# A change to a kernel

A Trainium2 kernel in Tile. Each change is traced through the code before it is run; then its result is given, and at the end why.

## The inputs

The reference program's inputs, by name, type and shape:

~~~text
x: float32 [2, 512, 64, 32]
L0_conv_Wq: float32 [576, 512]
L0_conv_Wk: float32 [576, 512]
L0_conv_Wv: float32 [512, 512]
L0_conv_Wout: float32 [512, 512]
L0_conv_bout: float32 [512]
L1_attn_Wqkv: float32 [512, 1536]
L1_attn_Wout: float32 [512, 512]
L1_attn_bout: float32 [512]
L1_attn_conv_w: float32 [8, 1, 33, 1]
L1_ffn_qidx: int32 [512, 512]
L1_ffn_scales: float32 [4096]
L1_ffn_W: float32 [512, 512]
~~~

## The kernel

This version passes the check below. Parts that the changes do not touch are left out, as marked.

~~~python
from contextlib import ExitStack
import numpy as np
import concourse.bass as bass
import concourse.tile as tile
from concourse import bass_isa, mybir
from concourse._compat import with_exitstack
from concourse.masks import make_identity
F32 = mybir.dt.float32
I32 = mybir.dt.int32
AF = mybir.ActivationFunctionType
ALU = mybir.AluOpType
AX = mybir.AxisListType
P = 128
B, C, H, W = 2, 512, 64, 32
S = H * W
KC = C // P
HEADS, D = 8, 64
NPAIR = HEADS // 2
TB = 512
NTB = S // TB
NST = S // P
# ... lines 22 to 49 left out
):
    nc = tc.nc
    dram = ctx.enter_context(tc.tile_pool(name="dram", bufs=1, space=bass.MemoryType.DRAM))
    const = ctx.enter_context(tc.tile_pool(name="const", bufs=1))
# ... lines 54 to 60 left out
    mean_w = const.tile([P, P], F32, name="mean_w")
    nc.vector.memset(mean_w, 1.0 / C)
    eps = const.tile([P, 1], F32, name="eps")
# ... lines 64 to 66 left out
    b1_sb = const.tile([P, KC], F32, name="b1_sb")
# ... lines 68 to 115 left out
    def layer_norm(pool, xb, name):
        mean = ms_bank(f"mean_{name}")
        for k in range(KC):
            nc.tensor.matmul(mean, lhsT=mean_w, rhs=xb[:, k, :], start=k == 0, stop=k == KC - 1)
        xn = pool.tile([P, KC, TB], F32, tag="xn", name=f"xn_{name}", bufs=2)
        for k in range(KC):
            nc.vector.tensor_tensor(xn[:, k, :], xb[:, k, :], mean, ALU.subtract)
        var = ms_bank(f"var_{name}")
        for k in range(KC):
            sq = pool.tile([P, TB], F32, tag="sq", name=f"sq_{name}_{k}", bufs=2)
            nc.scalar.activation(sq, xn[:, k, :], AF.Square)
            nc.tensor.matmul(var, lhsT=mean_w, rhs=sq, start=k == 0, stop=k == KC - 1)
        rstd = pool.tile([P, TB], F32, tag="rstd", name=f"rstd_{name}", bufs=2)
        nc.scalar.activation(rstd, var, AF.Sqrt, bias=eps, scale=1.0)
# ... lines 130 to 134 left out
        pp = sc_bank(f"pp_{name}")
# ... lines 136 to 174 left out
    with ExitStack() as a_ctx:
# ... lines 176 to 178 left out
        kvpool = a_ctx.enter_context(tc.tile_pool(name="kv0", bufs=1))
        ppool = a_ctx.enter_context(tc.tile_pool(name="p0", bufs=2))
        lnpool = a_ctx.enter_context(tc.tile_pool(name="ln0", bufs=2))
# ... lines 182 to 184 left out
                xb = xpool.tile([P, KC, TB], F32, tag="xb", name=f"x0_{b}_{t}")
# ... lines 186 to 202 left out
        for b in range(B):
# ... lines 204 to 241 left out
            for t in range(NTB):
# ... lines 243 to 246 left out
                xn = layer_norm(lnpool, xb, f"0_{b}_{t}")
# ... lines 248 to 266 left out
    with ExitStack() as b_ctx:
        with tc.tile_pool(name="bandrow", bufs=1) as brow:
# ... lines 269 to 367 left out
        def product(lhsT, rhs, name):
# ... lines 369 to 429 left out
    for b in range(B):
# ... lines 431 to 436 left out
        with ExitStack() as c_ctx:
            w1 = c_ctx.enter_context(tc.tile_pool(name=f"w1_{b}", bufs=2))
            kvpool = c_ctx.enter_context(tc.tile_pool(name=f"kv1_{b}", bufs=1))
            ppool = c_ctx.enter_context(tc.tile_pool(name=f"p1_{b}", bufs=2))
            for hp in range(NPAIR):
# ... lines 442 to 498 left out
                def second1(i, p):
# ... lines 500 to 506 left out
                    for t in range(2):
                        st = 2 * i + t
                        name = f"1_{b}_{hp}_{st}"
                        acc = ms_bank(f"acc_{name}")
# ... lines 511 to 545 left out
        with ExitStack() as d_ctx:
            w2 = d_ctx.enter_context(tc.tile_pool(name=f"w2_{b}", bufs=1))
            xpool = d_ctx.enter_context(tc.tile_pool(name=f"xb1_{b}", bufs=3))
            lnpool = d_ctx.enter_context(tc.tile_pool(name=f"ln1_{b}", bufs=2))
            wo1_sb = w2.tile([P, NPAIR, C], F32, name=f"wo1_sb{b}")
            nc.sync.dma_start(wo1_sb, chunked(wo1))
            for t in range(NTB):
                toks = slice(t * TB, (t + 1) * TB)
                xb = xpool.tile([P, KC, TB], F32, tag="xb", name=f"x1_{b}_{t}")
                nc.sync.dma_start(xb, chunked(x1_d[b])[:, :, toks])
                residual_projection(wo1_sb, b1_sb, qos, t, xb, f"1_{b}_{t}")
                xn = layer_norm(lnpool, xb, f"1_{b}_{t}")
# ... lines 558 to 568 left out
Q = P // 4
# ... lines 570 to 578 left out
REST = object()
# ... lines 580 to 613 left out
):
    nc = tc.nc
    dram = ctx.enter_context(tc.tile_pool(name="dram1", bufs=1, space=bass.MemoryType.DRAM))
    const = ctx.enter_context(tc.tile_pool(name="const1", bufs=1))
# ... lines 618 to 621 left out
    apool = ctx.enter_context(tc.tile_pool(name="a1", bufs=2))
    lpool = ctx.enter_context(tc.tile_pool(name="l1", bufs=1))
    both = ExitStack()
    xpool = both.enter_context(tc.tile_pool(name="x1", bufs=NTB))
    kvpool = both.enter_context(tc.tile_pool(name="kv1", bufs=2))
# ... lines 627 to 644 left out
    def bank(name):
        return ps.tile([P, 512], F32, tag="pp", name=name)
# ... lines 647 to 659 left out
    def block_of(pool, tag, name):
        return pool.tile([P, KC, TB], F32, tag=tag, name=name)
    def row_of(name):
        return apool.tile([P, TB], F32, tag="rinv", name=name, bufs=3)
    mean_w = const.tile([P, P], F32, name="mean_w1")
# ... lines 665 to 667 left out
    eps = const.tile([P, 1], F32, name="eps1")
# ... lines 669 to 703 left out
    def drain(gen):
        for _ in gen:
            pass
    def gap(n=1):
        for _ in range(n):
# ... lines 709 to 730 left out
        tiles = []
# ... lines 732 to 787 left out
    class Heads0:
# ... lines 789 to 878 left out
        def products(self, tp, part, after):
            name = f"{self.name}_{tp}"
            def product(to, m, start=True):
# ... lines 882 to 888 left out
            def other(m):
# ... lines 890 to 930 left out
        def values_of_two(self, tp, part, after):
            name = f"v_{self.name}_{tp}"
            def product(to, m, start=True):
# ... lines 934 to 943 left out
            def other(m):
# ... lines 945 to 985 left out
        def units(self, xbs, parts, after=None, ready=None):
# ... lines 987 to 1011 left out
            else:
# ... lines 1013 to 1022 left out
                for tp in self.order:
                    then = parts[1 - tp] if tp == self.order[0] else after
                    steps = self.products(tp, parts[tp], None if self.couple else then)
                    if self.coupled and self.next and tp != self.order[0]:
                        steps = (step for step in steps if step is not REST)
# ... lines 1028 to 1093 left out
    def residual_units(b, t, xb, oTs, wo_sb, bias, name):
        toks = slice(t * TB, (t + 1) * TB)
        for m in range(KC):
            yp = bank(f"yp_{name}_{m}")
            for k in range(NPAIR):
                nc.tensor.matmul(
                    yp,
                    lhsT=wo_sb[:, k, m * P : (m + 1) * P],
                    rhs=oTs[k][:, toks],
                    start=k == 0,
                    stop=k == NPAIR - 1,
                )
            nc.vector.scalar_tensor_tensor(
                xb[:, m, :], yp, bias[:, m : m + 1], xb[:, m, :], ALU.add, ALU.add
            )
            yield
    def deviation(name):
        return apool.tile([P, TB], F32, tag="rstd", name=f"rstd_{name}", bufs=1)
    def statistics(xb, xn, part, name, squares, row, apart=False, back_to_exp=False):
        nc.vector.tensor_tensor(part, xb[:, :2, :], xb[:, 2:, :], ALU.add)
        nc.vector.tensor_tensor(part[:, 0, :], part[:, 0, :], part[:, 1, :], ALU.add)
        yield
        mean = bank(f"mean_{name}")
        nc.tensor.matmul(mean, lhsT=mean_w, rhs=part[:, 0, :], start=True, stop=True)
        nc.vector.tensor_tensor(xn, xb, mean.unsqueeze(1).to_broadcast([P, KC, TB]), ALU.subtract)
        yield
        sq, *others = squares()
        nc.scalar.activation(sq, xn[:, :2, :], AF.Square)
        n = 2 // len(others)
        for i, other in enumerate(others):
            nc.scalar.activation(other, xn[:, 2 + i * n : 2 + (i + 1) * n, :], AF.Square)
        if apart:
            yield
        for i, other in enumerate(others):
            to = sq[:, i * n : (i + 1) * n, :]
            nc.vector.tensor_tensor(to, to, other, ALU.add)
        nc.vector.tensor_tensor(sq[:, 0, :], sq[:, 0, :], sq[:, 1, :], ALU.add)
        yield
        var = bank(f"var_{name}")
        nc.tensor.matmul(var, lhsT=mean_w, rhs=sq[:, 0, :], start=True, stop=True)
        rstd = row()
        nc.scalar.activation(rstd, var, AF.Sqrt, bias=eps, scale=1.0)
        if back_to_exp:
            nc.scalar.activation(table, eps, AF.Exp)
        yield rstd
    def out0_units(b, t, xb, oTs):
        yield from residual_units(b, t, xb, oTs, wo_sb, b0_sb, f"f0_{b}_{t}")
        nc.gpsimd.dma_start(chunked(x1_d[b])[:, :, t * TB : (t + 1) * TB], xb)
    def norm0_steps(b, t, xb, xn, part, apart=False, halves=False):
        toks = slice(t * TB, (t + 1) * TB)
        name = f"n0_{b}_{t}"
        squares = lambda: (xb[:, :2, :], xb[:, 2:, :])
        for rstd in statistics(xb, xn, part, name, squares, lambda: deviation(name), apart, halves):
            yield
        wide = rstd.unsqueeze(1).to_broadcast([P, 2, TB])
        nc.vector.reciprocal(rstd, rstd)
        if halves:
            yield
        nc.gpsimd.tensor_tensor(xn[:, 2:, :], xn[:, 2:, :], wide, ALU.mult)
        nc.vector.tensor_tensor(xn[:, :2, :], xn[:, :2, :], wide, ALU.mult)
        nc.gpsimd.dma_start(chunked(xh_d[b])[:, :, toks], xn)
        yield
    def finish0_units(b, oTs, others, outs_done):
        def later_steps(steps, n):
            for _ in range(n):
                soon.append(lambda: next(steps, None))
        def load(t):
            xb = block_of(lpool, "xr", f"xr_f0_{b}_{t}")
            nc.sync.dma_start(xb, chunked(x[b])[:, :, t * TB : (t + 1) * TB])
            return xb
        def few(n):
            made = 0
            while made < n and (got := next(others, others)) is not others:
                if got is not GAP and got is not REST:
                    made += 1
                    yield
        xb = load(0)
        yield REST
        for t in range(NTB):
            yield from out0_units(b, t, xb, oTs)
            outs_done.append(t)
            xn = block_of(lpool, "xn", f"xn_f0_{b}_{t}")
            steps = norm0_steps(b, t, xb, xn, xn[:, :2, :], True, True)
            later_steps(steps, 1)
            yield REST
            for i, n in enumerate(FEW[t]):
                need_soon()
                next(steps)
                yield
                if i and t + 1 < NTB:
                    xb = load(t + 1)
                later_steps(steps, 2)
                yield from few(n)
                yield REST
        yield from few(99)
    def attention0(hd, filler, needed, n, before):
        steps = [(t, c) for t in range(NTB) for c in range(NST)]
        av, acc, first, late = None, None, None, None
        def scores(t, c):
# ... lines 1193 to 1205 left out
            nc.scalar.activation(p, sc, AF.Exp, scale=D**-0.5)
            return p
        def add(step, p):
            nonlocal acc, first
            t, c = step
            if c == 0:
                first = p
                acc = apool.tile([P, 2, TB], F32, tag="acc", name=f"acc_{hd.name}_{t}")
            else:
                nc.vector.tensor_tensor(acc, first if c == 1 else acc, p, ALU.add)
        def values(step, pp, its_acc):
# ... lines 1217 to 1220 left out
            for r in range(2):
                keys = slice(r * D, (r + 1) * D)
                for h in range(2):
                    half = slice(h * D, (h + 1) * D)
                    nc.tensor.matmul(
                        av[r][half, :], lhsT=hd.v[keys, c, half], rhs=pp[keys, h, :],
                        start=c == 0, stop=c == NST - 1,
                    )
            if c == NST - 1:
# ... lines 1230 to 1233 left out
        def sums(t, acc):
            rs = bank(f"rs_{hd.name}_{t}")
            sums_of(rs, acc)
            nc.scalar.copy(acc[:, 0, :LM], rs[:, :LM])
        def inverse(t, acc):
            o, few = hd.q[:, t * TB : (t + 1) * TB], acc[:, 0, :LM]
            nc.vector.reciprocal(few, few)
            rinv = row_of(f"rinv_{hd.name}_{t}")
# ... lines 1242 to 1249 left out
        for i in range(0, len(steps), GROUP):
            group = [(step, scores(*step)) for step in steps[i : i + GROUP]]
# ... lines 1252 to 1258 left out
            pending = [(step, p, acc) for step, p in group]
# ... lines 1260 to 1263 left out
            if burst:
                advance(filler, len(steps), True)
            if summed:
                inverse(*summed)
            if soon and not burst:
                soon.pop(0)()
            elif not burst and i // GROUP in table:
                advance(ffn_map)
        while needed in filler:
# ... lines 1273 to 1278 left out
    def table_rows(k, sc_sb, to, qi, qf, hits):
# ... lines 1280 to 1288 left out
        for i, level in enumerate(NF4):
# ... lines 1290 to 1297 left out
    def first_rows():
        sc_sb = load_scales()
        wl = block_of(lpool, "xn", "wl_f")
        tmp = block_of(lpool, "xr", "tmp_f")
        hits = block_of(lpool, "wo", "hits_f")
        for k in range(EARLY):
            yield from table_rows(
# ... lines 1305 to 1309 left out
    def feed_forward_map():
        sc_sb = load_scales()
        wl = block_of(lpool, "xn", "wl_f2")
        nc.sync.dma_start(wl[:, :EARLY, :], wl_d)
        tmp = block_of(lpool, "xr", "tmp_f2")
        for k in range(EARLY, KC):
            yield from table_rows(
                k, sc_sb, wl[:, k, :], tmp[:, 3, :].bitcast(I32), tmp[:, 0, :], [tmp[:, i, :] for i in (1, 2)]
            )
        wff_sb = block_of(lpool, "xr", "wff_f")
# ... lines 1320 to 1323 left out
        for m in range(KC):
# ... lines 1325 to 1329 left out
            row = row_of(f"mT_{m}")
            nc.scalar.copy(row, mp)
            nc.sync.dma_start(mT_d[:, m, :], row)
            yield
    def load_wo(w, name):
        wo_sb = block_of(lpool, "wo", name)
        nc.sync.dma_start(wo_sb, chunked(w))
        return wo_sb
    def start_scale():
        m2 = small.tile([P, 2], F32, name="m2")
        for j, s in enumerate((rsum, csum)):
# ... lines 1341 to 1344 left out
        nc.vector.reciprocal(zs[:, :1], zs[:, :1])
        nc.vector.tensor_scalar(zs[:, 1:], zs[:, :1], CUBE, None, ALU.mult)
    def write_bands():
        rows = block_of(lpool, "xn", "rows1").rearrange("p k n -> p (k n)")
# ... lines 1349 to 1353 left out
    class Combined:
        def __init__(self, x0, x1, room):
            self.x0, self.x1, self.room = x0, x1, room
        def sums(self):
# ... lines 1358 to 1361 left out
            def call(m, out, a, b):
                def run():
                    nc.vector.tensor_tensor(out, a, b, ALU.subtract)
# ... lines 1365 to 1372 left out
    class Pair:
# ... lines 1374 to 1376 left out
        def load_w(self, j, w=None):
            if w is None:
# ... lines 1379 to 1386 left out
        def combine_w(self):
# ... lines 1388 to 1390 left out
            def room(name):
                return row_of(f"{name}_{self.name}").rearrange("p (k n) -> p k n", k=4)
            def call(m, out, a, b, op=ALU.subtract):
# ... lines 1394 to 1418 left out
        def stored(self, j, part, tokens, toks, scale=True):
# ... lines 1420 to 1425 left out
            def most():
                nc.vector.tensor_reduce(
                    self.big[:, j, part : part + 1], tokens, AX.X, ALU.max, apply_absolute_value=True
                )
            scaled = [lambda: self.scaled(j)] if scale and toks.stop == S else []
# ... lines 1431 to 1450 left out
        def attend(self):
# ... lines 1452 to 1469 left out
            def calls(h):
                two = slice(2 * h, 2 * h + 2)
                x_h = X[h][:, :, :LM]
                def norm():
                    nc.vector.tensor_reduce(rs[:, two], x_h, AX.X, ALU.add)
                    nc.vector.reciprocal(rs[:, two], rs[:, two])
                def scale():
                    nc.vector.tensor_tensor(
                        x_h, x_h, rs[:, two].unsqueeze(2).to_broadcast([P, 2, LM]), ALU.mult
# ... lines 1479 to 1483 left out
                return norm, scale, sums
# ... lines 1485 to 1505 left out
        def prefetch_k(self):
            self.k = kvpool.tile([P, S], F32, tag="v", name=f"k2_{self.name}")
# ... lines 1508 to 1510 left out
        def prefetch_v(self):
            self.v = kvpool.tile([P, NST, P], F32, tag="v", name=f"v_{self.name}")
# ... lines 1513 to 1517 left out
        def attn3_begin(self):
            acc = zpool.tile([P, 2, 2, LM + 1], F32, tag="Q", name=f"acc3_{self.name}")
            acc = acc.rearrange("p h a b -> p (h a b)")[:, :1024]
            self.acc3 = acc.rearrange("p (h n) -> p h n", h=2)
# ... lines 1522 to 1543 left out
        def attn3_values(self, s):
            for j in range(2):
                c = 2 * s + j
                for h in range(2):
                    half = slice(h * D, (h + 1) * D)
                    nc.tensor.matmul(
                        self.av3[half, :LM],
                        lhsT=self.v[:, c, half],
                        rhs=self.p3[s][:, h, j * LM : (j + 1) * LM],
                        start=c == 0,
                        stop=c == NST - 1,
                    )
        def attn3(self):
            self.attn3_begin()
            for s in range(NST // 2 + 1):
                if s:
                    self.attn3_values(s - 1)
                if s < NST // 2:
# ... lines 1562 to 1564 left out
        def landmarks_values(self):
# ... lines 1566 to 1578 left out
            nc.vector.reciprocal(rinv[:, :LM], rinv[:, :LM])
# ... lines 1580 to 1597 left out
        def start_values(self):
            src = [self.Y[:, :, h * D : (h + 1) * D] for h in range(2)]
            wide = row_of(f"wide_{self.name}")[:, :LM]
            self.product_transposed(wide, src, self.X, "y0")
            yield
            tp = self.into_rows(wide, bank(f"tp_y0_{self.name}"))
# ... lines 1604 to 1606 left out
        def convolution(self, o):
            self.o = o
            for t in range(NTB):
                toks = slice(t * TB, (t + 1) * TB)
                cv = bank(f"cv_{self.name}_{t}")
                near = [c for c in range(4 * t - 1, 4 * t + 5) if 0 <= c < NST]
                for c in near:
                    at = c * P - HALO - t * TB
                    lo, hi = max(0, -at), min(BAND, TB - at)
                    for h in range(2):
                        half = slice(h * D, (h + 1) * D)
                        nc.tensor.matmul(
                            cv[half, at + lo : at + hi],
                            lhsT=self.v[:, c, half],
# ... lines 1621 to 1625 left out
                if o is not None:
                    nc.scalar.copy(o[:, toks], cv)
                else:
                    row = row_of(f"o_{self.name}_{t}")
                    nc.scalar.copy(row, cv)
                    nc.sync.dma_start(o_d[self.b, self.hp][:, toks], row)
# ... lines 1632 to 1653 left out
        def product_transposed(self, wide, src, X, name):
# ... lines 1655 to 1661 left out
            nc.scalar.copy(wide, wp[:, :LM])
        def into_rows(self, wide, tp):
            for t in range(2):
                nc.tensor.transpose(tp[:, t * P : (t + 1) * P], wide[:, t * P : (t + 1) * P], ident)
# ... lines 1666 to 1670 left out
        def pinv(self, chunk, last):
            def product(dst, lhsT, rhs, t):
# ... lines 1673 to 1676 left out
            def square(X, name):
# ... lines 1678 to 1680 left out
                product(blocks[1], X, X[:, :, P:], 1)
                product(blocks[0], X, X, 0)
                return blocks
            def less(out, scale, m, pr):
                nc.vector.scalar_tensor_tensor(out, m, scale, pr, ALU.mult, ALU.subtract)
            def less_in_blocks(out, scale, m, pr):
                for t in range(2):
                    cols = slice(t * P, LM + D)
                    less(out[:, t, cols], scale, m[:, t, cols], pr[t])
            M, R = self.M, self.R
# ... lines 1691 to 1704 left out
            wide = R[1][:, 0, :LM]
            for i, scale in enumerate((7.0 * CUBE, 15.0 * CUBE**2, 13.0 * CUBE**3)):
                self.product_transposed(wide, src, M, f"{i}")
                last(2 * i)
                tp = self.into_rows(wide, bank(f"tp_{i}_{self.name}"))
                dst = self.u if i == 2 else R[0][:, :, i * P : (i + 1) * P]
                for h in range(2):
                    half = slice(h * D, (h + 1) * D)
                    src[h] = dst[:, :, half]
                    less(src[h], scale, M[h][:, :, LM:], tp[:, :, half])
                last(2 * i + 1)
        def attn1_scores(self, t, j):
# ... lines 1717 to 1720 left out
            for h, sc in enumerate(scs):
# ... lines 1722 to 1726 left out
            for h, sc in enumerate(scs):
                nc.scalar.activation(p[:, h, :], sc, AF.Exp, scale=D**-0.5)
        def attn1_add(self, t):
            acc = self.acc1[t] = apool.tile([P, 2, 512], F32, tag="acc", name=f"acc1_{self.name}_{t}")
            nc.vector.tensor_tensor(acc, self.p1[t, 0], self.p1[t, 1], ALU.add)
        def attn1_values(self, t):
            av = self.av1[t] = side_bank(1, f"av1_{self.name}_{t}")
            for j in range(2):
                for h in range(2):
                    half = slice(h * D, (h + 1) * D)
                    nc.tensor.matmul(
                        av[half, :], lhsT=self.u[:, j, half], rhs=self.p1[t, j][:, h, :],
# ... lines 1739 to 1744 left out
        def attn1_inverse(self, t):
            few = self.acc1[t][:, 0, :LM]
            nc.vector.reciprocal(few, few)
            self.rinv1 = row_of(f"rinv1_{self.name}_{t}")
# ... lines 1749 to 1753 left out
    class Couple(Pair):
        def __init__(self, b, hp):
            self.b, self.hp, self.name = b, hp, f"v_{b}_{hp}"
        def begin(self):
            self.w = {1 - j: pairs[self.b][self.hp + j].load_w(2) for j in range(2)}
        def operands(self, w, x):
            parts = [slice(j * P, (j + 1) * P) for j in range(TB // P)]
            return [(part, [(x[:, k, part], w[:, k, :]) for k in range(2)]) for part in parts]
        def begin_landmarks(self, parts):
            pass
        def bounds(self):
            pass
        def stored(self, j, part, tokens, toks):
            nc.sync.dma_start(v_d[self.b, self.hp + 1 - j][:, toks], tokens)
            return [lambda: None]
    class Finish1:
        def __init__(self, b, t, os, xb, xn, t_by_t=False):
            self.b, self.t, self.os, self.xb, self.xn = b, t, os, xb, xn
            self.name = f"g_{b}_{t}"
            toks = slice(t * TB, (t + 1) * TB)
            if t_by_t:
                nc.gpsimd.dma_start(xb, chunked(x1_d[b])[:, :, toks])
                return
# ... lines 1777 to 1793 stand in the diff
            yield from gap(2)
            next(steps)
            yield
            next(steps)
            yield GAP
            next(steps)
            yield from gap(2)
            next(steps)
            yield
        def map_units(self, bank_of, parts=1):
            def rest(m, fp, cols):
                xb, toks = self.xb, slice(self.t * TB + cols.start, self.t * TB + cols.stop)
                y = row_of(f"y_{self.name}_{m}_{cols.start}")[:, cols]
                nc.vector.tensor_tensor(y, fp[:, cols], self.rstd[:, cols], ALU.mult)
                nc.vector.tensor_tensor(xb[:, m, cols], y, xb[:, m, cols], ALU.add)
                nc.sync.dma_start(chunked(out[self.b])[:, m, toks], xb[:, m, cols])
            last = None
            for m in range(KC):
                fp = bank_of(m, f"fp_{self.name}_{m}")
                n = TB // (parts if m == KC - 1 else 1)
                for lo in range(0, TB, n):
                    cols = slice(lo, lo + n)
                    for k in range(KC):
                        nc.tensor.matmul(
                            fp[:, cols], lhsT=mT[:, k, m * P : (m + 1) * P], rhs=self.xn[:, k, cols],
                            start=k == 0, stop=k == KC - 1,
                        )
                    if last is not None:
                        rest(*last)
                    last = m, fp, cols
# ... lines 1824 to 1842 stand in the diff
        hd.next = nxt
    made, plain = {}, lambda n: heads[n].plain
    def parts_for(n):
        if n not in made:
            made[n] = [tokens_of(todo[n][0], n, xbs, tp) for tp in range(2)]
            before = [m for m in made if m < n and todo[m][0] == todo[n][0]]
            if before:
                tp = heads[n].order[0]
                made[n][tp] = made[before[-1]][tp]
        return made[n]
    def units_of(n, ready=None):
        after = parts_for(1)[0] if n == 0 else None
        return heads[n].units(xbs, None if plain(n) else parts_for(n), after, ready)
    loaded, ffn_map = [], [first_rows()]
    cur = heads[0]
    cur.w, cur.we = w0_first, we0_first
    drain(units_of(0))
    oTs, end = [], None
    for n, (b, hp) in enumerate(todo[:-1]):
        nb, nhp = todo[n + 1]
        if nb != b:
# ... lines 1864 to 1867 left out
        if n == NPAIR:
            outs_done = []
            units = finish0_units(b - 1, last_oTs, units_of(n + 1, lambda: len(outs_done) == NTB), outs_done)
            next(units)
        else:
            units = units_of(n + 1)
        if n == NPAIR + 1:
            ffn_map.append(feed_forward_map())
        end = attention0(cur, [units], units, n, end)
        oTs.append(cur.q)
        if n == 3:
            while ffn_map:
                advance(ffn_map)
            wo_sb = loaded.pop()
# ... lines 1882 to 1896 left out
    def first_room(tp):
        def room(x1lo):
            t1, t2, t4 = (tpool.tile([P, 2, TB], F32, tag=f"t{j}", name=f"t{j}_early_{tp}") for j in (1, 2, 4))
            t3 = block_of(mpool, "m", "t3_early")[:, :2, :] if tp else x1lo
            return t1, t2, t3, t4
        return room
    def first_products():
# ... lines 1904 to 1907 left out
        for tp in (1, 0):
            part = parts_early[tp]
            if tp:
                d = kvpool.tile([P, S], F32, tag="k", name=f"kq_{pair.name}_{tp}")
            else:
                d = kvpool.tile([P, S], F32, tag="v", name=f"kq_{pair.name}_{tp}")
            d = d.rearrange("p (j t n) -> p j t n", j=2, t=2)
            def product(to, m, start=True):
                while m not in pair.ws or m not in part.of:
                    soon.pop(0)()
                w, x = pair.ws[m], part.of[m]
# ... lines 1919 to 1923 left out
            def other(m):
                to = bank(f"pc{m}_{pair.name}_{tp}")
                product(to, m)
                return to
            def begin(row, t, bank):
                nc.scalar.copy(d[:, row, t, :], bank)
            def add(row, t, bank):
                nc.vector.tensor_tensor(d[:, row, t, :], bank, d[:, row, t, :], ALU.add)
            pc = other(2)
            begin(0, 0, pc)
            pu = bank(f"pu_{pair.name}_{tp}")
            product(pu, 1)
            add(0, 0, pu)
            yield
            pc = other(5)
            begin(0, 1, pc)
            begin(1, 1, pc)
            product(pu, 6, False)
            add(0, 1, pu)
            yield
            pc = other(3)
            add(0, 1, pc)
            product(pu, 7, False)
            add(1, 1, pu)
            yield
            pc = other(4)
            begin(1, 0, pc)
            add(1, 0, pu)
            for row in range(2):
                toks = slice(tp * 2 * TB, (tp + 1) * 2 * TB)
                sums, *_, most = pair.stored(1 - row, tp, d[:, row].rearrange("p t n -> p (t n)"), toks, False)
# ... lines 1955 to 1962 left out
    units = first_products()
    next(units)
    attention0(cur, [units], units, len(BURSTS) - 1, end)()
    need_soon()
    oTs.append(cur.q)
    class Unit:
        def __init__(self, pair, tp, part):
            self.pair, self.tp, self.part = pair, tp, part
            self.name = f"{pair.name}_{tp}"
        def begin(self, banks_of, tag):
            d = kvpool.tile([P, S], F32, tag=tag, name=f"kq_{self.name}")
            self.d, self.left = d.rearrange("p (j t n) -> p j t n", j=2, t=2), 2
            self.u, self.c, self.b = banks_of(self.name)
        def product(self, to, m, start=True):
            for n, (cols, operands) in enumerate(self.pair.operands(self.pair.ws[m], self.part.of[m])):
                for k, (left, right) in enumerate(operands):
                    nc.tensor.matmul(
                        to[:, cols], lhsT=left, rhs=right,
                        start=start and n + k == 0, stop=k == 1, skip_group_check=True,
                    )
        def chained(self, m, row, t):
            self.product(self.u, m, m == 1)
            nc.scalar.copy(self.d[:, row, t, :], self.u)
        def add(self, bank, row, t):
            d = self.d[:, row, t, :]
            nc.vector.tensor_tensor(d, bank, d, ALU.add)
        def done(self, j):
# ... lines 1990 to 1992 left out
            def last():
                most()
                self.left -= 1
            later.extend(calls)
            last_of_all.append(last)
    later, last_of_all = [], []
    def one():
        (later or last_of_all).pop(0)()
    def some(n=1):
        for _ in range(n):
            if later or last_of_all:
                one()
    def until(ready):
        while not ready():
            one()
    def products(units, banks_of, between, meanwhile, at_end):
        def need(u, m):
            until(lambda: m in u.pair.ws and m in u.part.of)
        def chained(u, m, row, t):
            need(u, m)
            u.chained(m, row, t)
# ... lines 2014 to 2017 left out
        def third(u):
            need(u, 3)
            u.product(u.b, 3, False)
# ... lines 2021 to 2025 left out
        last = None
        for n, u in enumerate(units):
            kept = 3 - u.pair.b
            if n >= kept:
                until(lambda: not units[n - kept].left)
# ... lines 2031 to 2035 left out
            if last:
                fourth(last)
                yield
            u.product(u.c, 2)
# ... lines 2040 to 2043 left out
            yield from meanwhile(u, 2)
            if last:
                third(last)
# ... lines 2047 to 2051 left out
            u.product(u.b, 5)
# ... lines 2053 to 2058 left out
            yield from meanwhile(u, 7)
            last = u
        fourth(last)
        yield
        at_end()
        third(last)
        yield
    def others(items, parts, banks_of, before, next_item, after=lambda tp: None, early=None):
        units = [Unit(item, tp, part) for item in items for tp, part in enumerate(parts)]
        order = {item: n for n, item in enumerate(items)}
        fronts, at = {}, {}
        for n, item in enumerate(items):
            prev = items[n - 1] if n else before
            if prev is not None and not isinstance(prev, Couple):
                first, second = ((0, 7), (1, 2)) if early and n + 1 == len(items) else ((1, 2), (1, 7))
# ... lines 2074 to 2078 left out
        def meanwhile(u, m):
            prev, first = at.get((u.pair, (u.tp, m)), (None, None))
            if prev is None:
                return
            if first:
                if early and u.pair is items[-1]:
                    until(lambda: not units[-3].left)
# ... lines 2086 to 2088 left out
            else:
# ... lines 2090 to 2093 left out
                if early and u.pair is items[-1]:
# ... lines 2095 to 2109 left out
        yield from products(units, banks_of, between, meanwhile, early or (lambda: None))
        after(1)
        until(lambda: not units[-1].left)
# ... lines 2113 to 2138 left out
    more = [others(items[0], list(parts), banks_first, pairs[0][0], items[1][0], load_next)]
    b = B - 1
    def as_block(tile):
        return tile.rearrange("p a b -> p (a b)").rearrange("p (k n) -> p k n", k=KC)
    xbs_ = [
        block_of(lpool, "xr", "xr_f0_1"),
        as_block(kvpool.tile([P, NST, P], F32, tag="v", name="xr_f0_2")),
    ]
    xns_ = [block_of(lpool, "xn", "xn_f0_1"), block_of(mpool, "m", "xn_f0_2")]
    def norm0(t):
        part = apool.tile([P, 2, TB], F32, tag="acc", name=f"part_f0_{t}")
        return norm0_steps(b, t, xbs_[t % 2], xns_[t % 2], part, True)
    def out0(t):
        xb = xbs_[t % 2]
        nc.sync.dma_start(xb, chunked(x[b])[:, :, t * TB : (t + 1) * TB])
        return out0_units(b, t, xb, oTs)
    for _ in out0(0):
        some()
    norms, outs = [], []
    def norm_of_all():
        for t in range(NTB):
# ... lines 2160 to 2170 left out
    for c in ORDER:
# ... lines 2172 to 2175 left out
        elif c == "o":
            if next(outs[0]) == KC - 1:
                drain(outs.pop())
        else:
            outs.append((m for m, _ in enumerate(out0(int(c)))))
    over = True
    for t, tag in enumerate(("xr", "xn")):
        next_xhs.append(block_of(lpool, tag, f"xh_1_{t}"))
# ... lines 2184 to 2187 left out
    zpool = both.enter_context(tc.tile_pool(name="z1", bufs=1))
    banks.close()
    ps = ctx.enter_context(tc.tile_pool(name="ps2", bufs=4, space=bass.MemoryType.PSUM))
# ... lines 2191 to 2194 left out
    def second_of_first():
        pair = todo[0]
        yield from pair.attn3()
        landmarks, start, conv = pair.landmarks_values(), pair.start_values(), convolution(0)
        for part in (landmarks, conv, conv, landmarks, start, conv, conv):
            next(part)
            yield
        drain(conv)
        next(start)
        yield
    def late_buffer(name):
        return block_of(xpool, "xb", name).rearrange("p k n -> p (k n)")
# ... lines 2207 to 2210 left out
        for _ in first:
            some(2)
        todo[0].iteration_start()
    for i, _ in enumerate(others(items[1], parts, banks_second, None if items[0][-1] is not pairs[0][-1] else pairs[0][-1], None, early=first_starts)):
        if i == 8:
            mT = block_of(mpool, "m", "mT1")
            nc.sync.dma_start(mT, mT_d)
            b1_sb = const.tile([P, KC], F32, name="b1_f")
            nc.sync.dma_start(b1_sb, b1)
            wo_sb = load_wo(wo1, "wo_f1")
# ... lines 2221 to 2224 left out
            next(first, None)
    halves = small.tile([P, P], F32, name="halves_f", bufs=1)
    nc.gpsimd.memset(halves, 0.0)
    nc.gpsimd.memset(halves[:D, :D], 1.0)
    nc.gpsimd.memset(halves[D:, D:], 1.0)
    until(lambda: not later + last_of_all)
    def check_bounds():
        n_bounds = 3 * B * NPAIR
        bp = bank("bp_f")
        nc.tensor.matmul(bp[:, :n_bounds], lhsT=halves, rhs=bound, start=True, stop=True)
        ok = small.tile([P, n_bounds], F32, name="ok_f")
        nc.vector.tensor_scalar(ok, bp[:, :n_bounds], SAFE, None, ALU.is_lt)
        oks = small.tile([P, 1], F32, name="oks_f")
        nc.vector.tensor_reduce(oks, ok, AX.X, ALU.min)
        nc.vector.tensor_scalar(oks, oks, -1.0, 1.0, ALU.mult, ALU.add)
        nc.gpsimd.partition_all_reduce(bad, oks, P, bass_isa.ReduceOp.max)
    todo[1].prefetch_k()
    todo[0].prefetch1(kvpool.tile([P, S], F32, tag="k", name="q2_first"))
    finish, early, outs_early = [], [], []
    for n, pair in enumerate(todo):
        before = todo[n - 1] if n else None
# ... lines 2246 to 2252 stand in the diff
            after.prefetch_v()
            after.attn3_begin()
        if n:
            pair.prefetch1(kvpool.tile([P, S], F32, tag="k", name=f"q2_{pair.name}"))
        def turn(c, i):
            if n >= NPAIR:
                at = min(4 * c, 4 * NTB + 2 * (c - NTB)) + i
                for _ in range(int(TURNS.split("|")[n - NPAIR][at])):
                    advance(finish)
                if n == NPAIR + 3:
                    for _ in range(int(OUTS[at])):
                        next(outs_early[0], None)
        def chunk(c):
            nonlocal landmarks, conv
            if c == 0 and n > 1:
                todo[n - 2].attn1_end(n_ones)
            if before and 0 < c <= n_ones:
                before.attn1_end(c - 1)
            if n == NPAIR and c == 1:
                finish.append(finish1_units(1, [p.o for p in todo[:NPAIR]], early))
# ... lines 2273 to 2275 left out
            if c == NTB:
# ... lines 2277 to 2305 left out
        def last(i):
            nonlocal start
            for part in LAST.split("|")[i] if after else "":
                if part == "l":
                    drain(landmarks)
                    start = after.start_values()
                else:
                    next({"c": conv, "s": start}[part])
# ... lines 2314 to 2333 left out
            turn(NTB + 1, i)
        landmarks = start = conv = None
        n_ones = NTB - 1
        pair.pinv(chunk, last)
    def last_attn1():
        pair, ended = todo[-1], []
        pair.attn1_add(0)
        for t in range(NTB):
            for j in range(2 if t else 0):
                pair.attn1_scores(t, j)
                if ended:
                    pair.attn1_end(ended.pop())
# ... lines 2346 to 2356 left out
    def last_block(t):
        xb = as_block(qopool.tile([P, NST, P], F32, tag="qo", name=f"xb_g_0_{t}"))
        xn = lambda: block_of(lpool, ("xn", "xr")[t % 2], f"xn_g_0_{t}")
        return Finish1(0, t, [p.o for p in todo[NPAIR:]], xb, xn)
    def turns(units, *others):
        for other in others:
            next(units if other is None else other)
        drain(units)
    def deviation_of(t):
        def row():
            tile = zpool.tile([P, 2, LM + D], F32, tag=f"M{t % 2}", name=f"rstd_g_0_{t}")
            return tile.rearrange("p a b -> p (a b)")[:, :TB]
        return row
    ones_last = last_attn1()
    for c in TAIL:
        if c == "f":
            advance(finish)
        elif c == "n":
            fs = [last_block(t) for t in range(NTB)]
            outs = [f.out_units() for f in fs]
            st = [f.steps(deviation_of(t)) for t, f in enumerate(fs)]
# ... lines 2378 to 2380 left out
    drain(ones_last)
    todo[-1].attn1_end(NTB - 1)
    drain(outs[1])
    next(st[0])
    for t in range(NTB):
        maps = fs[t].map_units(wide_banks, 1 if t + 1 < NTB else 2)
        if t + 1 < NTB:
            if t:
                next(st[t + 1])
            turns(maps, None, st[t + 1], None, st[t + 1], None, None, st[t + 1])
        else:
            drain(maps)
        if t + 2 < NTB:
            drain(outs[t + 2])
# ... lines 2395 to 2433 left out
    time = np.stack([np.cos(theta), np.sin(theta)], axis=1).reshape(2 * nt, W)
# ... lines 2435 to 2456 left out
def kernel(**inputs):
    import concourse.bacc as _bacc
    from concourse.bass_utils import run_bass_kernel_spmd as _run
# ... lines 2460 to 2472 left out
~~~

## The check

Each version is built for the chip and then run in the instruction-level simulator with its race detector on. The run must end, and the outputs must be finite and agree with the reference within bounds. A version can fail by a data race, a semaphore race, a deadlock, NaN or inf, wrong values, a read of memory that it has not written, or a refusal by the build. The simulator fills memory that was never written with NaN and refuses most reads of bytes that still belong to an earlier tile. Tile gives a tile its slot at its first write; tiles of one tag take their slots in the order in which the code first writes them, while other ready work may be reordered; a deadlock over slots is found when the kernel is built.

## Change 1, to the kernel above

~~~diff
--- before.py
+++ after.py
@@ -1777,17 +1777,45 @@
             for m in range(KC):
                 nc.sync.dma_start(xb[:, m, :], chunked(x1_d[b])[:, m, toks])
         def out_units(self):
-            return residual_units(self.b, self.t, self.xb, self.os, wo_sb, b1_sb, self.name)
+            units = residual_units(self.b, self.t, self.xb, self.os, wo_sb, b1_sb, self.name)
+            for _ in range(KC - 1):
+                next(units)
+                yield
+            self.xn = self.xn()
+            part = self.xn[:, 0, :]
+            nc.vector.tensor_tensor(part, self.xb[:, 0, :], self.xb[:, 1, :], ALU.add)
+            nc.vector.tensor_tensor(part, part, self.xb[:, 2, :], ALU.add)
+            next(units)
+            yield
         def steps(self, row, apart=False):
-            def squares():
-                sq = apool.tile([P, 2, TB], F32, tag="acc", name=f"sq_{self.name}")
-                return sq, *(row_of(f"sq{k}_{self.name}").unsqueeze(1) for k in (2, 3))
-            self.xn = self.xn()
-            for rstd in statistics(self.xb, self.xn, self.xn[:, :2, :], self.name, squares, row, apart):
-                if rstd is not None:
-                    nc.vector.reciprocal(rstd, rstd)
-                    self.rstd = rstd
+            xb, xn = self.xb, self.xn
+            part = xn[:, 0, :]
+            nc.vector.tensor_tensor(part, part, xb[:, 3, :], ALU.add)
+            yield
+            mean = bank(f"mean_{self.name}")
+            nc.tensor.matmul(mean, lhsT=mean_w, rhs=part, start=True, stop=True)
+            wide = mean.unsqueeze(1).to_broadcast([P, 2, TB])
+            for half in (slice(0, 2), slice(2, 4)):
+                nc.vector.tensor_tensor(xn[:, half, :], xb[:, half, :], wide, ALU.subtract)
+            yield
+            sq = apool.tile([P, 2, TB], F32, tag="acc", name=f"sq_{self.name}")
+            nc.scalar.activation(sq, xn[:, :2, :], AF.Square)
+            total, left = sq[:, 0, :], sq[:, 1, :]
+            nc.vector.tensor_tensor(total, total, left, ALU.add)
+            other = row_of(f"sq_{self.name}")
+            nc.scalar.activation(other, xn[:, 2, :], AF.Square)
+            nc.scalar.activation(left, xn[:, 3, :], AF.Square)
+            if apart:
                 yield
+            for one in (other, left):
+                nc.vector.tensor_tensor(total, total, one, ALU.add)
+            yield
+            var = bank(f"var_{self.name}")
+            nc.tensor.matmul(var, lhsT=mean_w, rhs=total, start=True, stop=True)
+            self.rstd = row()
+            nc.scalar.activation(self.rstd, var, AF.Sqrt, bias=eps, scale=1.0)
+            nc.vector.reciprocal(self.rstd, self.rstd)
+            yield
         def norm_units(self):
             steps = self.steps(lambda: deviation(self.name), True)
             next(steps)
@@ -1824,19 +1852,27 @@
                 yield
             rest(*last)
     def finish1_units(b, os, early):
-        for t in range(NTB):
-            if t == NTB - 1 and early:
-                f = early.pop()
-                yield from outs_early[0]
-                yield from f.norm_units()
-                yield from f.map_units(lambda m, name: bank(name))
-                return
+        product = lambda m, name: bank(name)
+        for t in range(NTB - 1):
             xb = block_of(lpool, "xr", f"xb_g_{b}_{t}")
             f = Finish1(b, t, os, xb, lambda: block_of(lpool, "xn", f"xn_g_{b}_{t}"), True)
             yield from gap(3 if t else 2)
             yield from f.out_units()
             yield from f.norm_units()
-            yield from f.map_units(lambda m, name: bank(name))
+            if t + 2 < NTB:
+                yield from f.map_units(product)
+        yield from outs_early[0]
+        maps, last = f.map_units(product), early.pop()
+        steps = last.steps(lambda: deviation(last.name), True)
+        next(steps)
+        for m in range(KC):
+            next(maps)
+            yield
+            if m == KC - 1:
+                drain(maps)
+            next(steps)
+        yield
+        yield from last.map_units(product)
     todo = [(b, hp) for b in range(B) for hp in range(NPAIR)]
     heads = [Heads0(b, hp) for b, hp in todo]
     for hd, nxt in zip(heads, heads[1:] + [None]):
@@ -2246,7 +2282,7 @@
         after = todo[n + 1] if n + 1 < len(todo) else None
         if n == NPAIR + 3:
             xb = as_block(kvpool.tile([P, NST, P], F32, tag="v", name="xb_g_early"))
-            xn = lambda: block_of(lpool, "xn", "xn_g_early")
+            xn = lambda: as_block(kvpool.tile([P, NST, P], F32, tag="v", name="xn_g_early"))
             early.append(Finish1(1, NTB - 1, [p.o for p in todo[:NPAIR]], xb, xn, True))
             outs_early.append(early[0].out_units())
         if after:
~~~

### Trace

1. The hunks, in order.
- `out_units`: now a generator. After three residual units it takes `self.xn = self.xn()` and writes `xn[:, 0, :]` from `xb` chunks 0 to 2, then runs the fourth unit.
- `steps`: `statistics` is written out inline. It uses tags "acc", "rinv" (one row, formerly two), "rstd" or `M0`/`M1`, and PSUM tag "pp".
- `finish1_units`: the maps of block 2 are interleaved with `last.steps` of the early block 3.
- `xn_g_early` moves from `lpool` tag "xn" to `kvpool` tag "v".

2. Arithmetic of `steps`. `part` is x0+x1+x2 from `out_units`, each chunk read after its residual add, plus `xb[:, 3, :]` in the first step. `norm_units` and the interleave run after the out units are exhausted. In the tail, `drain(outs[1])` and `drain(outs[t + 2])` precede the steps of those blocks. The driving of `outs[0]` is left out. The matmul reads `part` before the subtraction overwrites `xn[:, 0:2, :]`, which Tile orders as a write after a read. `total` is sq0+sq1+`other`+`left`, with `left` rewritten as the square of chunk 3 after its first use. All four squares enter once.

3. Operands. Each subtraction has one PSUM input, `wide`, which the Trainium skill, page PSUM — Partial Sum Buffer, allows for VectorE. All SBUF inputs start at partition 0. `as_block` of `[P, NST, P]` has 16·128 = 2048 elements, equal to KC·TB = 4·512. The shapes fit.

4. Yield counts. The old `steps` yielded 5 times with `apart`, 4 without. The new one yields after `part`, after the subtraction, at `if apart`, after the adds and after `rstd`: 5 and 4 again. In `finish1_units`, one `next(steps)` plus four in the loop is 5, so `last.rstd` exists before `last.map_units`. `maps` yields four times and `drain(maps)` emits the last `rest`. No generator runs dry.

5. Does `deviation(last.name)` with `bufs=1` collide with block 2's `rstd`? The readers are `rest` for m = 0 to 3. The fifth `next(steps)` calls `row()`, and it follows `drain(maps)` at `m == KC - 1`. Every reader is emitted earlier, so the release depends on nothing later.

6. PSUM, `ps2` with `bufs=4`. The order is fp0, mean, fp1 (rest 0), fp2 (rest 1), fp3 (rest 2), drain (rest 3), var. fp0 lives across one yield as before, and mean is freed by the subtraction in its own step. At most two tiles of this generator are live at a yield. `other` holds one of three "rinv" slots across one yield, while `y` rows take another and are consumed at once.

7. Tag "xn" in `lpool`, one slot. Blocks 0 to 2 each take it inside `out_units`, after the previous block's maps are emitted. The early block's `out_units` is driven by `OUTS` from `turn`, possibly while block 2 holds "xn". That is why `xn_g_early` leaves this tag, and the move removes that cycle.

8. Tag "v", `kvpool` with `bufs=2`. At `n == NPAIR + 3` (7, the last pair) `after` is None, so no new `prefetch_v` or `prefetch_k` follows the early tiles in the printed lines. `xb_g_early` is written by `nc.gpsimd.dma_start` at construction and holds one slot until the last `rest`. `xn_g_early` needs the other. The other candidates are `self.v` and `self.k` of pair 7. `self.v` was prefetched at n = 6, as `after`. Its readers are `attn3_values` and `convolution`, which `chunk` and `last` run for `after` during `pinv` of n = 6; `LAST` is skipped once `after` is None. `self.k` serves the landmark attention, which precedes the `pinv` of its pair. `attn1_values` reads `self.u` and `self.p1`, not `self.v`. On the printed lines both tiles are released before n = 7, so two slots serve two tiles. Lines 2277 to 2305 and 2314 to 2333 are left out. No later tile of tag "v" is printed: `last_block` uses `qopool` and `lpool`.

9. Tail, tags "xn" and "xr". `last_block(t)` takes "xn" for t = 0, 2 and "xr" for t = 1, 3. Formerly the tile was first written in `st[t]`. Now it is first written in `outs[t]`. Do those writes come too early?
- `drain(outs[2])` follows `turns(maps, ...)` of t = 0, which ends in `drain(units)`. All matmuls reading `fs[0].xn` are emitted. Closed.
- `drain(outs[3])` follows the maps of t = 1, likewise.
- `outs[0]` and `outs[1]` need the slots held by block 2 of `finish`: `xn_g_1_2` and `xb_g_1_2`. These are released by the maps of block 2 and `drain(maps)`.

10. Can `outs[0]` reach its "xn" write before `finish` has emitted those maps? If it did, the VectorE add would wait for the slot. The slot waits for the map matmuls, and these need `self.rstd` only in `rest`, plus PSUM banks. `yp` for m = 3 of `outs[0]` is a "pp" tile written in code order before fp tiles; its matmul and add read `xb` and `oTs`, not `xn`. The "xr" write in `drain(outs[1])` comes after the whole `TAIL` loop. The content of `TAIL` is left out.

11. Schedule length. The old generator spent, for block 3, the out units, about 9 norm yields and 4 map yields after block 2's 4 map yields. The new one spends 4 + 1 + 4 after the out units, so it is shorter, and fixed `TURNS` and `TAIL` counts finish it no later. `advance` is left out. `yield from outs_early[0]` and `next(outs_early[0], None)` both tolerate an exhausted generator. `maps` for block 2 is now emitted after the rest of the early out units, which depend on step 8's slot and on "pp" banks.

12. First reads. `last.steps` binds `self.xn` at its first `next`, after `outs_early[0]` is exhausted, so it is a tile. `st[0]` first runs at `next(st[0])` after the loop. Every chunk of `xn` is written by the subtraction before the squares and maps read it. No pool grows: both "v" tiles are 8 KiB per partition, the size of `[P, S]`.

13. Weighing. The sums are complete, yield counts match, and the single-slot tags are handed over in emission order. The riskiest new access is the first write of `xn_g_early` into the second "v" slot. It is closed by `if after:` guarding `after.prefetch_v()`, so pair 7 adds no further tile and its values are consumed in the previous turn. A slot deadlock remains possible through lines left out, but none follows from the printed ones. The forecast is a pass.

Verdict before the run: it passes the check (chance of passing: 72 in 100).

### Result

The version passed the check.

## Why change 1 passed

A near version deadlocked:

~~~text
DeadlockException: Deadlock detected!
Tile y_g_1_2_1_0_15952 (needed by I-15953, InstTensorTensor from kernel.py::1834) is waiting for a slot of tag 'rinv' of pool 'a1' (bufs=3); all of that tag's slots are held by rinv1_1_0_2_3_15907, sq2_g_1_3_15943, sq3_g_1_3_15944.
Tile sc1_1_0_3_0_0_0_15976 (needed by I-15978, InstMatmult from kernel.py::1723) is waiting for a slot of tag 'pp' of pool 'ps2' (bufs=4); all of that tag's slots are held by fp_g_1_2_1_15926, fp_g_1_2_2_15947, fp_g_1_2_3_15959, tp_2_1_0_3_15968.
If the tiles on a line above must be live at the same time, raise bufs= for their tag or give some of them another tag.
  line 2504, in kernel: with tile.TileContext(nc) as tc:
~~~

From that version to this one:

~~~diff
--- before.py
+++ after.py
@@ -1801,12 +1801,13 @@
             sq = apool.tile([P, 2, TB], F32, tag="acc", name=f"sq_{self.name}")
             nc.scalar.activation(sq, xn[:, :2, :], AF.Square)
-            others = [row_of(f"sq{k}_{self.name}") for k in (2, 3)]
-            for k, other in enumerate(others):
-                nc.scalar.activation(other, xn[:, 2 + k, :], AF.Square)
+            total, left = sq[:, 0, :], sq[:, 1, :]
+            nc.vector.tensor_tensor(total, total, left, ALU.add)
+            other = row_of(f"sq_{self.name}")
+            nc.scalar.activation(other, xn[:, 2, :], AF.Square)
+            nc.scalar.activation(left, xn[:, 3, :], AF.Square)
             if apart:
                 yield
-            total = sq[:, 0, :]
-            for other in (sq[:, 1, :], *others):
-                nc.vector.tensor_tensor(total, total, other, ALU.add)
+            for one in (other, left):
+                nc.vector.tensor_tensor(total, total, one, ALU.add)
             yield
             var = bank(f"var_{self.name}")
~~~

The tightest place is tag "rinv" of `apool` (`bufs=3`) in the new interleave of `finish1_units`, where `next(maps)` for block 2 alternates with `next(steps)` for the early block. The rule comes from the code and the message: a tile waits until its tag has a free slot.

After the trip `m == 1`, `steps` stops at `if apart: yield` with its square rows unread. A "rinv" row that `attn1_inverse` took earlier is still held, as the message shows. The next `next(maps)` follows with no yield of `finish1_units` in between and emits `rest` for m = 1, which needs `y`.

In the near version, `others = [row_of(...) for k in (2, 3)]` held two rows. The message lists all three slots: `rinv1_1_0_2_3_15907`, `sq2_g_1_3_15943` and `sq3_g_1_3_15944`. So `y_g_1_2_1_0_15952` waited, three `fp_g_1_2` banks stayed held beside `tp_2_1_0_3_15968`, and `sc1_1_0_3_0_0_0_15976` got no "pp" slot. The message does not say why the holders are never released; the likely cause is that their readers stand behind these waits. The build found the deadlock, so no program resulted.

This version adds `total` and `left` first, then reuses `left` for the square of chunk 3. Only `other = row_of(...)` stays live, so `other`, `rinv1` and `y` fill exactly three slots. The original kernel also holds two rows, but `norm_units` finishes before `map_units`, so no `y` falls in that window.

The trace in hindsight. Step 6 decided it: `other` holds one "rinv" slot across one yield. It missed the third holder, the `rinv1` row of `attn1_inverse`, so the margin is zero: 1 + 1 + 1 = 3 slots.

Step 11 is false in "about 9 norm yields": `norm_units` is printed in full and yields 2 + 1 + 1 + 2 + 1 = 7 times, counting `gap(2)`, whose body is left out, as two.

Step 12 is false in saying that `st[0]` first runs at `next(st[0])` after the loop. Without `apart`, `self.rstd` is set at the fourth `next`, and `rest` of `fs[0]` needs it, so three calls come earlier, in lines left out. By the same count `st[1]` gets only three printed calls, so its first call comes before `drain(outs[1])`, and that call needs `self.xn` to be a tile already. Step 2 is therefore wrong that `drain(outs[1])` precedes the steps of block 1, and step 10 is wrong to place the "xr" write in `drain(outs[1])`.

Step 8 rested on left-out lines for the release of `self.v` and `self.k`. Steps 9 to 11 rested on the unprinted `TAIL`, `TURNS`, `OUTS` and `advance`. The clean build settles the slot doubts over "v", "xn" and "xr". The chip was not run.

To carry over. When a change interleaves two generators that draw on one pool tag, count at each yield the tiles of that tag whose last read or write is still to come. Include those held by the code that runs between the yields, and check that `bufs` leaves a slot for the next first write.
